# A change to a kernel

A Trainium2 kernel in raw Bass. Each change is traced through the code before it is run; then its result is given, and at the end why.

## The inputs

The reference program's inputs, by name, type and shape:

~~~text
x: float32 [4, 256, 128]
ctx_1024: float32 [4, 256, 128]
L0_xattn_Wq: float32 [128, 128]
L0_xattn_bq: float32 [128]
L0_xattn_Wk: float32 [128, 128]
L0_xattn_bk: float32 [128]
L0_xattn_Wv: float32 [128, 128]
L0_xattn_bv: float32 [128]
L0_xattn_Wo: float32 [128, 128]
L0_xattn_bo: float32 [128]
L0_ffn_W_exp: float32 [128, 512]
L0_ffn_b_exp: float32 [512]
L0_ffn_up_weights: float32 [9, 256, 2, 2]
L0_ffn_up_bias: float32 [512]
L0_ffn_down_weights: float32 [9, 256, 2, 2]
L0_ffn_W_con: float32 [512, 128]
L0_ffn_b_con: float32 [128]
L0_ffn_down_bias: float32 [128]
L1_xattn_Wq: float32 [128, 128]
L1_xattn_bq: float32 [128]
L1_xattn_Wk: float32 [128, 128]
L1_xattn_bk: float32 [128]
L1_xattn_Wv: float32 [128, 128]
L1_xattn_bv: float32 [128]
L1_xattn_Wo: float32 [128, 128]
L1_xattn_bo: float32 [128]
L1_ffn_input_ids: int32 [2, 64]
L1_ffn_gate_w: float32 [16, 128]
L1_ffn_gate_b: float32 [16]
L1_ffn_w13: float32 [16, 128, 128]
L1_ffn_w2: float32 [16, 128, 64]
L1_ffn_w13_s: float32 [128, 128]
L1_ffn_w2_s: float32 [128, 64]
~~~

## The kernel

This version passes the check below. Parts that the changes do not touch are left out, as marked.

~~~python
import concourse.bass as bass
from concourse import mybir
from contextlib import ExitStack
BATCH, SEQ, D = 4, 256, 128
TOK = BATCH * SEQ
HEADS, DH = 16, 8
PAIRS = HEADS // 2
CH = 512
NCH = TOK // CH
LAYERS = 2
UPL = 2 * BATCH
TERMS_Q = (0, 0, 0, 1, 1, 2)
TERMS_K = (0, 1, 2, 0, 1, 0)
SHIFT = DH * len(TERMS_Q)
HID = 512
BLK = HID // D
EDGE = 254
INTER = 64
EXPERTS = 16
EPAIRS = EXPERTS // 2
TOPK = 4
ROUTE_SCALE = 2.5
EPS = 1e-5
SCALE = DH ** -0.5
EXP_LN = "natural_log_exp_and_others"
GELU = "gelu_and_others"
SILU = "silu_and_others"
BQ, BK, BO, BCON, BDOWN, BUP = 0, 2, 4, 6, 7, 8
def build_program(nc, xT, ctxT, wqkv, woq, cols, mix, bv, gate_b, wexp, wcon, eup, edn, gu, gus, w2p, w2s,
                  gwT, consts, sel, fixed, outT):
    f32, bf16, u16, u32 = mybir.dt.float32, mybir.dt.bfloat16, mybir.dt.uint16, mybir.dt.uint32
    ACT, ALU, AX = mybir.ActivationFunctionType, mybir.AluOpType, mybir.AxisListType
    bounce = nc.dram_tensor("bounce", [4 * LAYERS, len(TERMS_Q), D, CH], bf16).ap()
    with ExitStack() as ctx:
        def sb(name, shape, dt=f32):
            return ctx.enter_context(nc.sbuf_tensor(name, shape, dt))
        def pb(name, shape):
            return ctx.enter_context(nc.psum_tensor(name, shape, f32))
        def sem(name):
            return ctx.enter_context(nc.semaphore(name))
# ... lines 41 to 43 left out
        xn = sb("xn", [D, TOK])
# ... lines 45 to 52 left out
        K = sb("K", [D, 2, PAIRS, TOK], bf16)
        Q = sb("Q", [D, PAIRS, TOK], bf16)
        V = sb("V", [D, 2 * BATCH, HEADS, 32])
        terms = sb("terms", [D, 2, 3, CH], bf16)
        rest = sb("rest", [D, 2, CH])
        P = sb("P", [D, 4, 2, 2, SEQ])
# ... lines 59 to 64 left out
        sq = sb("sq", [D, 2, CH])
# ... lines 66 to 91 left out
        SB = pb("SB", [D, 2, 2, CH])
        MB = pb("MB", [D, 2, CH])
        OB = pb("OB", [D, CH])
        GB = pb("GB", [D, CH])
# ... lines 96 to 99 left out
        eps_set, k_zero0, k_zero1, v_ones, comb_zero = (sem(n) for n in (
            "eps_set", "k_zero0", "k_zero1", "v_ones", "comb_zero"))
        gb_made, gb_read = sem("gb_made"), sem("gb_read")
        squared, rstd_done, xn_done = sem("squared"), sem("rstd_done"), sem("xn_done")
        k_projected, k_read, split_done = (sem(n) for n in ("k_projected", "k_read", "split_done"))
        bounced = [sem(f"bounced{m}") for m in range(4 * LAYERS)]
# ... lines 106 to 114 left out
        gate_mm, silu_done, prod_done, hid_done = sem("gate_mm"), sem("silu_done"), sem("prod_done"), sem("hid_done")
        hid_used, moe_added = sem("hid_used"), sem("moe_added")
        dve_self, pool_self = sem("dve_self"), sem("pool_self")
        stored = sem("stored")
        def chunk(c):
            return slice(c * CH, (c + 1) * CH)
        PROJ = [(0, 1, 0), (0, 0, 0), (0, 1, 1), (0, 0, 1), (1, 1, 0), (1, 0, 0), (1, 1, 1), (1, 0, 1)]
        NORM = [(0, 0), (0, 1), (1, 0), (2, 0), (1, 1), (2, 1), (3, 0), (3, 1)]
        def unit(U):
            l, u = divmod(U, UPL)
            return l, u // 2, u % 2
        def queries(b):
            return slice(b * SEQ, (b + 1) * SEQ)
        UNITS = LAYERS * UPL
        def maxima(U, *which):
            return [("maximum", U, i) for i in which]
        EXTRA = {
            0: {(0, "late"): [("stack", 3)]},
            1: {(3, "late"): [("fw", 0)]},
            2: {(1, "late"): [("fw", 1)], (3, "late"): [("fw", 2)]},
            3: {(3, "late"): [("fw", 3)]},
            4: {(1, "late"): [("project", 4), ("stack", 4)], (3, "late"): [("out", 0, 0)]},
            5: {(0, "early"): [("centre", 2)], (1, "early"): [("average", 2)], (1, "late"): [("normed", 2)], (2, "late"): [("up", 0)],
                (3, "late"): [("down", 0)]},
            6: {(0, "early"): [("centre", 3)], (1, "early"): [("average", 3)], (1, "late"): [("normed", 3)], (2, "late"): [("project", 5), ("stack", 5)],
                (3, "late"): [("values", 0)]},
            7: {(0, "late"): [("project", 6)]},
            8: {(0, "early"): [("centre", 4)], (1, "early"): [("average", 4)], (1, "late"): [("normed", 4)], (2, "late"): [("up", 1)],
                (3, "late"): [("down", 1)]},
            9: {(0, "early"): [("centre", 5)], (1, "early"): [("average", 5)], (1, "late"): [("normed", 5)], (2, "late"): [("project", 7)],
                (3, "late"): [("values", 1)]},
            10: {(0, "late"): [("stack", 7)]},
            11: {(0, "late"): maxima(12, 0, 1, 2, 3), (1, "late"): maxima(12, 4, 5, 6, 7) + [("turn", 12)],
                 (2, "late"): maxima(13, 0, 1, 2, 3), (3, "late"): maxima(13, 4, 5, 6, 7)},
            12: {(2, "late"): [("out", 1, 0)]},
            13: {(0, "early"): [("centre", 6)], (1, "early"): [("average", 6)], (1, "late"): [("normed", 6)], (2, "late"): [("logits", 0)]},
            14: {(2, "late"): [("comb", 0)]},
        }
        PLAN = {(U, k): [] for U in range(UNITS + 1) for k in range(-1, 4)}
        for U in range(UNITS):
            extra = EXTRA.get(U, {})
            later = U + 2 if U + 2 < UNITS and U + 2 not in (8, 9, 12, 13) else None
            for k in range(4):
                m = maxima(later, 2 * k, 2 * k + 1) if later else []
                steps = PLAN[U, k]
                steps += m[0:1] + extra.get((k, "early"), [])
                if k == 1 and U and U not in (8, 12):
                    steps += [("weighted", U - 1, 1)]
                if k == 3:
                    steps += [("weighted", U, 0)]
                steps += m[1:]
                if k == 0 and U + 1 < UNITS and U + 1 not in (8, 12):
                    steps += [("turn", U + 1)]
                if k == 2 and U and U not in (8, 12):
                    steps += [("invert", U - 1)]
                steps += extra.get((k, "late"), [])
        ALL = range(8)
        PLAN[0, -1] = maxima(0, *ALL) + [("turn", 0)] + maxima(1, *ALL)
        PLAN[8, -1] = [("weighted", 7, 1), ("invert", 7)] + maxima(8, *ALL) + \
            [("turn", 8)] + maxima(9, 0, 1) + [("out", 0, 1, (0,))] + maxima(9, 2) + [("out", 0, 1, (1,))] + \
            maxima(9, 3) + [("out", 0, 1, (2,))] + maxima(9, 4) + [("out", 0, 1, (3,)), ("stack", 6)] + \
            maxima(9, 5, 6, 7)
        PLAN[12, -1] = [("weighted", 11, 1), ("invert", 11)]
        PLAN[UNITS, -1] = [("weighted", UNITS - 1, 1), ("invert", UNITS - 1)]
        def up_at(c):
            return next(point[0] for point, steps in PLAN.items() if ("up", c) in steps)
        def do_plan(engine_steps, pair=None):
            for (U, k), steps in PLAN.items():
                if pair and U < UNITS and k >= 0:
                    pair(U, k)
                for step, *args in steps:
                    if step in engine_steps:
                        engine_steps[step](*args)
        gb_no = {}
        block = ctx.enter_context(nc.Block())
        @block.tensor
        def _(pe):
            CENTRE, MEAN, EYE = (cst[:, i, :] for i in range(3))
            def mm(out, lhsT, rhs, start=True, stop=True):
                return nc.tensor.matmul(out, lhsT, rhs, start=start, stop=stop)
            def take_gb(*step):
                if gb_no:
                    pe.wait_ge(gb_read, len(gb_no))
                gb_no[step] = len(gb_no) + 1
            def centre(n):
                s, c = NORM[n]
                take_gb("centre", n)
                if s == 0:
                    pe.wait_ge(x_in[c], 16)
                    pe.wait_ge(cst_in, 16)
                mm(GB[:, :], CENTRE, x[:, chunk(c)]).then_inc(gb_made, 1)
            def average(n):
                s, c = NORM[n]
                take_gb("average", n)
                pe.wait_ge(squared, n + 1)
                mm(GB[:, :], MEAN, sq[:, c, :]).then_inc(gb_made, 1)
            def project_first_keys(c):
                if c == 0:
                    pe.wait_ge(wqkv_in, 16)
                else:
                    pe.wait_ge(k_read, 1)
                pe.wait_ge(cx_in[c], 16)
                mm(OB[:, :], w_qkv[:, 0, 1, :], cx[:, chunk(c)]).then_inc(k_projected, 1)
            def project(m):
                l, is_k, c = PROJ[m]
                take_gb("project", m)
                if not is_k:
                    pe.wait_ge(xn_done, NORM.index((2 * l, c)) + 1)
                src = cx if is_k else xn
                mm(GB[:, :], w_qkv[:, l, is_k, :], src[:, chunk(c)]).then_inc(gb_made, 1)
            def value_products(bank, l, c):
                for t in range(4):
                    at = c * CH + t * D
                    last = mm(bank[:, D * t:D * t + D], cx[:, at:at + D], w_qkv[:, l, 2, :])
                return last
            def next_values(c):
                take_gb("values", c)
                value_products(GB, 1, c).then_inc(gb_made, 1)
            def maxima(U, i):
                l, b, g = unit(U)
                k, qt = divmod(i, 2)
                p = 4 * g + k
                if i == 0 and U % 4 == 0:
                    c = b // 2
                    pe.wait_ge(stacked[PROJ.index((l, 1, c))], 2 * 16)
                    pe.wait_ge(stacked[PROJ.index((l, 0, c))], (2 + 2 * l) * 16)
                    if U == 0:
                        pe.wait_ge(fixed_in, 4 * 16)
                        pe.wait_ge(k_zero0, 2)
                    if U == 4:
                        pe.wait_ge(k_zero1, 2)
                if 8 * U + i >= 2:
                    pe.wait_ge(max_red, 8 * U + i - 1)
                elif i == 0:
                    pe.wait_ge(v_done, 2)
                q0 = b * SEQ + qt * D
                mm(MB[:, i % 2, :].rearrange("p (h s) -> p h s", h=2), Q[:, p, q0:q0 + D],
                   K[:, :, p, queries(b)]).then_inc(max_mm, 1)
            def turn(U):
                take_gb("turn", U)
                pe.wait_ge(max_red, 8 * (U + 1))
                for qt in range(2):
                    last = mm(GB[0:8, D * qt:D * qt + D], nm[:, U % 2, qt, :], EYE)
                last.then_inc(gb_made, 1)
            def scores(U, k):
                l, b, g = unit(U)
# ... lines 261 to 271 left out
            ups = []
            def weighted(U, half):
                l, b, g = unit(U)
                pe.wait_ge(exp_done, 4 * U + 2 * half + 2)
# ... lines 276 to 286 left out
            def out_project(l, c, parts=range(4)):
                for i in parts:
                    if i == 0:
                        take_gb("out", l, c)
                        pe.wait_ge(attn_done, UPL * l + 4 * c + 4)
                        if l == 0 and c == 0:
                            pe.wait_ge(wo_in, 16)
                    last = mm(GB[:, :], w_o[:, l, i, :], attn[:, i, chunk(c)], start=i == 0, stop=i == 3)
                    if i == 3:
                        last.then_inc(gb_made, 1)
            def fw(step):
                take_gb("fw", step)
                if step == 0:
                    pe.wait_ge(fw_pool, 1)
                    for b in range(BLK):
                        last = mm(GB[:, D * b:D * b + D], e_up[:, b, EDGE - D:EDGE], w_exp[:, b, 0:D])
                elif step == 1:
                    for b in range(BLK):
                        last = mm(GB[:, b:b + 1], e_up[:, b, EDGE - D:EDGE], w_exp[:, b, D:D + 1])
                elif step == 2:
                    pe.wait_ge(fw_pool, 2)
                    for b in range(BLK):
                        last = mm(GB[:, D * b:D * b + D], e_dn[:, b, EDGE - D:EDGE], w_con[:, b, :])
                else:
                    pe.wait_ge(fw_pool, 3)
                    for b in range(BLK):
                        last = mm(GB[:, D * b:D * b + D], g_up[:, b, 0:D], EYE)
                last.then_inc(gb_made, 1)
            def up(c):
                take_gb("up", c)
                pe.wait_ge(xn_done, NORM.index((1, c)) + 1)
                pe.wait_ge(o_copied, up_at(c))
                for k in range(BLK):
                    if k >= 2:
                        pe.wait_ge(gelu_done, 3 * c + k - 1)
                    mm((OB, GB)[k % 2][:, :], w_up[:, k, :], xn[:, chunk(c)])\
                        .then_inc(up_mm if k < BLK - 1 else gb_made, 1)
                ups.append(c)
            def down(c):
                take_gb("down", c)
                pe.wait_ge(gelu_done, 3 * c + 3)
                for k in range(BLK):
                    last = mm(GB[:, :], w_dn[:, k, :], attn[:, k, chunk(c)], start=k == 0, stop=k == BLK - 1)
                last.then_inc(gb_made, 1)
            def router_logits(c):
                take_gb("logits", c)
                pe.wait_ge(moe_in, 7 * 16)
                pe.wait_ge(xn_done, NORM.index((3, c)) + 1)
                for t in range(4):
                    at = c * CH + t * D
                    last = mm(GB[:, 16 * t:16 * t + 16], xn[:, at:at + D], w_g[:, :])
                last.then_inc(gb_made, 1)
            def turn_weights(c):
                take_gb("comb", c)
                pe.wait_ge(comb_done, c + 1)
                for t in range(4):
                    last = mm(GB[0:16, D * t:D * t + D], route[:, 6 + c, t, :], EYE)
                last.then_inc(gb_made, 1)
            steps = {"centre": centre, "average": average, "project": project, "values": next_values,
                     "out": out_project, "fw": fw, "up": up, "down": down, "logits": router_logits,
                     "comb": turn_weights, "maximum": maxima, "turn": turn, "weighted": weighted}
            centre(0)
            project_first_keys(0)
            average(0)
            project(1)
            project_first_keys(1)
            centre(1)
            for c in range(NCH):
                value_products(MB[:, c, :], 0, c).then_inc(v_mm, 1)
            average(1)
            project(3)
            pe.wait_ge(k_read, 2)
            do_plan(steps, scores)
            beside = {0: (out_project, 1, 1), 1: (centre, 7), 2: (average, 7), 3: (router_logits, 1), 6: (turn_weights, 1)}
            pe.wait_ge(exp_done, 4 * UPL * LAYERS)
            pe.wait_ge(max_red, 8 * UPL * LAYERS)
            for c in range(NCH):
                pe.wait_ge(combT_done, 2 * (c + 1))
                def down_product(e):
                    i = (EPAIRS + 1) * c + e
                    rows = D if e < EPAIRS else INTER
                    if i == 0:
                        pe.wait_ge(o_copied, UPL * LAYERS)
                    if e == 0 and c:
                        pe.wait_ge(moe_added, c)
                    if e < EPAIRS:
                        pe.wait_ge(hid_done, EPAIRS * c + e + 1)
                    else:
                        pe.wait_ge(prod_done, i + 1)
                    w = w_2[:, e, :] if e < EPAIRS else w_2s[INTER:D, :]
                    mm(OB[:, :], w, hid_t[D - rows:D, i % 2, :], start=e == 0, stop=e == EPAIRS).then_inc(hid_used, 1)
                for e in range(EPAIRS + 1):
# ... lines 379 to 382 left out
                    for j in range(2 if e < EPAIRS else 1):
                        w = w_gu[:, e, j, :] if e < EPAIRS else w_gus[:, :]
                        last = mm(SB[:, i % 2, j, :], w, xn[:, chunk(c)])
                    if e < EPAIRS:
                        last = mm(MB[:, i % 2, :], selt[:, e, :], combT[:, c, :])
                    last.then_inc(gate_mm, 1)
                    if c == 0 and e in beside:
                        step, *args = beside[e]
                        step(*args)
                    if e:
# ... lines 393 to 395 left out
        def _(sp):
            def send_terms(m):
                is_k = PROJ[m][1]
                sp.wait_ge(split_done, m + 1)
                t = terms[:, m % 2, :, :]
                if is_k:
                    parts = ((0, 3, t), (3, 5, t[:, 0:2, :]), (5, 6, t[:, 0:1, :]))
                else:
                    parts = ((0, 3, t[:, 0:1, :].broadcast_to([D, 3, CH])),
                             (3, 5, t[:, 1:2, :].broadcast_to([D, 2, CH])), (5, 6, t[:, 2:3, :]))
                for t0, t1, src in parts:
                    sp.dma_start(bounce[m, t0:t1, :, :].rearrange("t r n -> r t n"), src).then_inc(bounced[m], 16)
            def stack(m):
                l, is_k, c = PROJ[m]
                sp.wait_ge(bounced[m], 48)
                if l:
                    sp.wait_ge(scored, 4 * 4 * (c + 1))
                for hh in range(2):
                    dst = K[64 * hh:64 * hh + SHIFT, hh, :, chunk(c)] if is_k \
                        else Q[64 * hh:64 * hh + SHIFT, :, chunk(c)]
                    src = bounce[m, :, 64 * hh:64 * hh + 64, :].rearrange("t (d p) n -> t d p n", d=DH)
                    sp.dma_start(dst, src).then_inc(stacked[m], 16)
                if l and not is_k:
                    for hh in range(2):
                        sp.dma_start(Q[64 * hh + SHIFT:64 * hh + SHIFT + 2, :, chunk(c)].bitcast(u16),
                                     fixed[1, 0:PAIRS * CH].rearrange("(p n) -> p n", p=PAIRS)
                                     .partition_broadcast(2)).then_inc(stacked[m], 16)
            def shift_rows(U):
                l, b, g = unit(U)
                sp.wait_ge(gb_read, gb_no["turn", U])
                for hh in range(2):
                    for t in range(2):
                        row = 64 * hh + SHIFT + t
                        sp.dma_start(Q[row:row + 1, 4 * g:4 * g + 4, queries(b)], nmT[4 * hh:4 * hh + 4, U % 2, t, :])\
                            .then_inc(shift_in[U % 2], 16)
            sp.dma_start(x[:, chunk(0)], xT[:, chunk(0)]).then_inc(x_in[0], 16)
            sp.dma_start(cx[:, chunk(0)], ctxT[:, chunk(0)]).then_inc(cx_in[0], 16)
            sp.dma_start(x[:, chunk(1)], xT[:, chunk(1)]).then_inc(x_in[1], 16)
            sp.dma_start(cx[:, chunk(1)], ctxT[:, chunk(1)]).then_inc(cx_in[1], 16)
            for hh in range(2):
                sp.dma_start(K[64 * hh + SHIFT:64 * hh + 64, hh, :, :].bitcast(u16),
                             fixed[0].rearrange("(p n) -> p n", p=PAIRS).partition_broadcast(64 - SHIFT))\
                    .then_inc(fixed_in, 16)
                sp.dma_start(Q[64 * hh + SHIFT:64 * hh + 64, :, :].bitcast(u16),
                             fixed[1].rearrange("(p n) -> p n", p=PAIRS).partition_broadcast(64 - SHIFT))\
                    .then_inc(fixed_in, 16)
            sp.dma_start(bvb[:, :, :], bv.rearrange("l d -> (l d)").partition_broadcast(D)).then_inc(bv_in, 16)
            send_terms(0)
            send_terms(1)
            stack(0)
            stack(1)
            send_terms(2)
            stack(2)
            send_terms(3)
            do_plan({"project": send_terms, "stack": stack, "turn": shift_rows})
            for c in range(NCH):
                sp.wait_ge(moe_added, c + 1)
                sp.dma_start(outT[:, chunk(c)], x[:, chunk(c)]).then_inc(stored, 16)
            sp.wait_ge(stored, 16 * NCH)
        @block.gpsimd
        def _(pool):
            steps = [0]
            def link(ins):
                steps[0] += 1
                ins.then_inc(pool_self, 1)
                pool.wait_ge(pool_self, steps[0])
            for hh in range(2):
                nc.gpsimd.memset(K[64 - 64 * hh:128 - 64 * hh, hh, :, chunk(1)].bitcast(u32), 0).then_inc(k_zero1, 1)
                pool.wait_ge(k_zero1, hh + 1)
            nc.gpsimd.memset(V[:, :, :, DH:32], 1.0).then_inc(v_ones, 1)
            pool.wait_ge(v_ones, 1)
            nc.gpsimd.memset(combT[:, :, :].bitcast(u32), 0).then_inc(comb_zero, 1)
            pool.wait_ge(comb_zero, 1)
            pool.wait_ge(stacked[1], 2 * 16)
            for dst, src in ((e_up[:, :, :], eup), (e_dn[:, :, :], edn), (mixc[:, :, :, :, :], mix),
# ... lines 471 to 489 left out
            def mix_blocks(k, low, dst, src, n):
                s4 = src.rearrange("p (h l) n -> p h l n", h=2)
                d4 = dst.rearrange("p (h l) n -> p h l n", h=2)
                for i, t in ((0, mix_a), (1, mix_b)):
                    s = s4[:, :, i:i + 1, :] if low else s4[:, i:i + 1, :, :]
                    t4 = t[:, :, 0:n].rearrange("p (h l) n -> p h l n", h=2)
                    cc = mixc[:, k, :, :, i:i + 1].broadcast_to([D, 2, 2, n])
                    ins = nc.gpsimd.tensor_tensor(t4, s.broadcast_to([D, 2, 2, n]), cc, ALU.mult)
                    link(ins)
                return nc.gpsimd.tensor_tensor(d4, mix_a[:, :, 0:n].rearrange("p (h l) n -> p h l n", h=2),
                                               mix_b[:, :, 0:n].rearrange("p (h l) n -> p h l n", h=2), ALU.add)
            link(mix_blocks(2, False, w_con[:, :, :], w_con[:, :, :], D))
            mix_blocks(3, True, w_con[:, :, :], w_con[:, :, :], D).then_inc(fw_pool, 1)
            def normalise(U):
                l, b, g = unit(U)
                pool.wait_ge(o_rinv, U + 1)
                if l and U % 4 == 0:
                    pool.wait_ge(gb_read, gb_no["down", b // 2])
                nc.gpsimd.tensor_tensor(attn[:, 2 * g:2 * g + 2, queries(b)],
                                        o_raw[:, U % 2, :].rearrange("p (h q) -> p h q", h=2),
                                        rinv[:, U % 2, :].rearrange("p (h q) -> p h q", h=2),
                                        ALU.mult).then_inc(attn_done, 1)
            def load_experts():
                for dst, src in ((w_gu[:, :, :, :], gu), (w_2[:, :, :], w2p), (w_gus[:, :], gus), (w_2s[INTER:D, :], w2s),
                                 (w_g[:, :], gwT), (selt[:, :, :].bitcast(u16), sel),
                                 (gbb[:, :], gate_b.partition_broadcast(D))):
                    pool.dma_start(dst, src).then_inc(moe_in, 16)
            def mix_up():
                pool.wait_ge(gb_read, gb_no["fw", 1])
                pool.wait_ge(fw_pool, 2)
                link(mix_blocks(0, True, g_up[:, :, :], g_up[:, :, :], D + 1))
                mix_blocks(1, False, g_up[:, :, :], g_up[:, :, :], D + 1).then_inc(fw_pool, 1)
            def after_weighted(U, half):
                if half:
                    normalise(U)
                    if U == 1:
                        mix_up()
                        load_experts()
            do_plan({"weighted": after_weighted})
        @block.scalar
        def _(act):
            act.dma_start(cst[:, :, :], consts).then_inc(cst_in, 16)
            act.dma_start(w_qkv[:, :, :, :], wqkv).then_inc(wqkv_in, 16)
            act.dma_start(col[:, :], cols).then_inc(col_in, 16)
            def square(n):
                c = NORM[n][1]
                act.wait_ge(gb_read, gb_no["centre", n])
                nc.scalar.activation(sq[:, c, :], xn[:, chunk(c)], ACT.Square).then_inc(squared, 1)
            def rstd_of(n):
                c = NORM[n][1]
                act.wait_ge(gb_made, gb_no["average", n])
                nc.scalar.activation(rstd[:, c, :], GB[:, :], ACT.Ln, bias=eps[:, 0:1]).then_inc(gb_read, 1)
                act.wait_ge(gb_read, gb_no["average", n])
                nc.scalar.activation(rstd[:, c, :], rstd[:, c, :], ACT.Exp, scale=-0.5).then_inc(rstd_done, 1)
            def exps(U, k):
                i = 4 * U + k
                act.wait_ge(scored, i + 1)
                if i >= 4:
                    act.wait_ge(pv_done, (i - 4) // 2 + 1)
                nc.scalar.activation(P[:, i % 4, :, :, :].rearrange("p k h q -> p (k h q)"),
                                     SB[:, i % 2, :, :].rearrange("p k n -> p (k n)"),
                                     ACT.Exp, scale=SCALE).then_inc(exp_done, 1)
            def invert(U):
                act.wait_ge(spread, U + 1)
                if U >= 2:
                    act.wait_ge(attn_done, U - 1)
                nc.scalar.activation(o_raw[:, U % 2, :], OB[:, :], ACT.Copy).then_inc(o_copied, 1)
                nc.scalar.activation(rinv[:, U % 2, :], sums[:, U % 2, :], ACT.Ln).then_inc(o_logged, 1)
                act.wait_ge(o_logged, U + 1)
                nc.scalar.activation(rinv[:, U % 2, :], rinv[:, U % 2, :], ACT.Exp, scale=-1.0).then_inc(o_rinv, 1)
            def gelu(c):
                act.preload_act_table_set(GELU)
                for k in range(BLK):
                    if k < BLK - 1:
                        act.wait_ge(up_mm, 3 * c + k + 1)
                    else:
                        act.wait_ge(gb_made, gb_no["up", c])
                    nc.scalar.activation(attn[:, k, chunk(c)], (OB, GB)[k % 2][:, :], ACT.Gelu,
                                         bias=b_up[:, k:k + 1]).then_inc(gelu_done if k < BLK - 1 else gb_read, 1)
                act.preload_act_table_set(EXP_LN)
            def router_exp(c):
                act.wait_ge(gb_made, gb_no["logits", c])
                nc.scalar.activation(route[:, c, :, :], GB[:, 0:64].rearrange("p (t e) -> p t e", e=EXPERTS),
                                     ACT.Exp, scale=-1.0).then_inc(gb_read, 1)
            steps = {"centre": square, "average": rstd_of, "up": gelu, "logits": router_exp,
                     "invert": invert}
            act.preload_act_table_set(EXP_LN)
            act.wait_ge(eps_set, 1)
            square(0)
            rstd_of(0)
            square(1)
            rstd_of(1)
            do_plan(steps, exps)
            beside = {1: (square, 7), 2: (rstd_of, 7), 3: (router_exp, 1)}
            for c in range(NCH):
                for e in range(EPAIRS + 1):
                    i = (EPAIRS + 1) * c + e
                    rows = D if e < EPAIRS else INTER
                    if i == 0:
                        act.preload_act_table_set(SILU)
                    act.wait_ge(gate_mm, i + 1)
                    if i >= 2:
                        act.wait_ge(prod_done, i - 1)
                    nc.scalar.activation(gate_t[D - rows:D, i % 2, :], SB[0:rows, i % 2, 0, :], ACT.Silu).then_inc(silu_done, 1)
                    if c == 0 and e in beside:
                        step, *args = beside[e]
                        if step == rstd_of:
                            act.preload_act_table_set(EXP_LN)
                        step(*args)
                        if step == router_exp:
                            act.preload_act_table_set(SILU)
        @block.vector
        def _(dve):
            links = [0]
            def link(ins):
                links[0] += 1
                ins.then_inc(dve_self, 1)
                dve.wait_ge(dve_self, links[0])
            def split(m):
                l, is_k, c = PROJ[m]
                bank = OB if (l, is_k) == (0, 1) else GB
                bias = col[:, (BK if is_k else BQ) + l:(BK if is_k else BQ) + l + 1]
                t = terms[:, m % 2, :, :]
                r = rest[:, m % 2, :]
                if bank is OB:
                    dve.wait_ge(k_projected, c + 1)
                else:
                    dve.wait_ge(gb_made, gb_no["project", m])
                if m == 0:
                    dve.wait_ge(col_in, 16)
                if m >= 2:
                    dve.wait_ge(bounced[m - 2], 48)
                link(nc.vector.tensor_scalar(t[:, 0, :], bank[:, :], bias, None, ALU.add))
                read = nc.vector.scalar_tensor_tensor(r, bank[:, :], bias, t[:, 0, :], ALU.add, ALU.subtract)
                if bank is OB:
                    read.then_inc(k_read, 1)
                    dve.wait_ge(k_read, c + 1)
                else:
                    read.then_inc(gb_read, 1)
                    dve.wait_ge(gb_read, gb_no["project", m])
                link(nc.vector.tensor_copy(t[:, 1, :], r))
                nc.vector.tensor_tensor(t[:, 2, :], r, t[:, 1, :], ALU.subtract).then_inc(split_done, 1)
            def centred(n):
                c = NORM[n][1]
                dve.wait_ge(gb_made, gb_no["centre", n])
                nc.vector.tensor_copy(xn[:, chunk(c)], GB[:, :]).then_inc(gb_read, 1)
            def normed(n):
                c = NORM[n][1]
                dve.wait_ge(rstd_done, n + 1)
                nc.vector.tensor_tensor(xn[:, chunk(c)], xn[:, chunk(c)], rstd[:, c, :], ALU.mult).then_inc(xn_done, 1)
            def add_value_bias(l, c, bank):
                bias = bvb[:, l, :].rearrange("p (h d) -> p h d", d=DH)
                for t in range(4):
                    last = nc.vector.tensor_tensor(V[:, 4 * c + t, :, 0:DH],
                                                   bank[:, D * t:D * t + D].rearrange("p (h d) -> p h d", d=DH),
                                                   bias, ALU.add)
                return last
            def first_values(c):
                dve.wait_ge(v_mm, c + 1)
                if c == 0:
                    dve.wait_ge(bv_in, 16)
                    dve.wait_ge(v_ones, 1)
                add_value_bias(0, c, MB[:, c, :]).then_inc(v_done, 1)
            def next_values(c):
                dve.wait_ge(gb_made, gb_no["values", c])
                dve.wait_ge(pv_done, 2 * 4 * (c + 1))
                add_value_bias(1, c, GB).then_inc(gb_read, 1)
            def reduce(U, i):
                k, qt = divmod(i, 2)
                dve.wait_ge(max_mm, 8 * U + i + 1)
                nc.vector.tensor_reduce(nm[:, U % 2, qt, k:8:4], MB[:, i % 2, :].rearrange("p (h s) -> p h s", h=2),
                                        AX.X, ALU.max, negate=True).then_inc(max_red, 1)
            def split_max(U):
                dve.wait_ge(gb_made, gb_no["turn", U])
                if U >= 2:
                    dve.wait_ge(shift_in[U % 2], 64 * (U // 2))
                link(nc.vector.tensor_copy(nmT[:, U % 2, 0, :], GB[0:8, 0:SEQ]))
                nc.vector.tensor_tensor(nmT[:, U % 2, 1, :], GB[0:8, 0:SEQ], nmT[:, U % 2, 0, :],
                                        ALU.subtract).then_inc(gb_read, 1)
            def spread_sums(U):
                dve.wait_ge(pv_done, 2 * (U + 1))
                if U >= 2:
                    dve.wait_ge(attn_done, U - 1)
                nc.vector.stream_shuffle(sums[:, U % 2, :], OB[:, :], [DH] * 32).then_inc(spread, 1)
            def residual(c, bias, *step):
                dve.wait_ge(gb_made, gb_no[step])
                nc.vector.scalar_tensor_tensor(x[:, chunk(c)], GB[:, :], bias, x[:, chunk(c)],
                                               ALU.add, ALU.add).then_inc(gb_read, 1)
            def add_attention(l, c, parts=(3,)):
                if 3 in parts:
                    residual(c, col[:, BO + l:BO + l + 1], "out", l, c)
            def add_ffn(c):
                dve.wait_ge(b_built, 1)
                residual(c, b_dn[:, 0:1], "down", c)
            def fw_read(step):
                dve.wait_ge(gb_made, gb_no["fw", step])
                if step == 1:
                    dst, src = g_up[:, :, D:D + 1], GB[:, 0:BLK].unsqueeze(2)
                else:
                    dst = (g_up[:, :, 0:D], None, w_dn[:, :, :], w_up[:, :, :])[step]
                    src = GB[:, :].rearrange("p (b n) -> p b n", b=BLK)
                if step == 3:
                    nc.vector.tensor_tensor(b_dn[:, :], col[:, BCON:BCON + 1], col[:, BDOWN:BDOWN + 1], ALU.add)\
                        .then_inc(b_built, 1)
                    link(nc.vector.tensor_tensor(b_up[:, :], g_up[:, :, D:D + 1].rearrange("p b o -> p (b o)"),
                                                 col[:, BUP:BUP + BLK], ALU.add))
                nc.vector.tensor_copy(dst, src).then_inc(gb_read, 1)
            def routing(c):
                ex, sc, bi, le, ws = (route[:, i, :, :] for i in (c, 2, 3, 4, 5))
                dve.wait_ge(gb_read, gb_no["logits", c])
                link(nc.vector.tensor_scalar(ex, ex, 1.0, None, ALU.add))
                link(nc.vector.reciprocal(sc, ex))
                link(nc.vector.tensor_tensor(bi, sc, gbb[:, :].unsqueeze(1).broadcast_to([D, 4, EXPERTS]), ALU.add))
                for t in range(4):
                    ins = nc.vector.max(top[:, t, :], bi[:, t, :])
                link(ins)
                link(nc.vector.memset(top[:, :, TOPK:8], -3.0e38))
                for t in range(4):
                    ins = nc.vector.match_replace(out=le[:, t, :], in_to_replace=top[:, t, :], in_values=bi[:, t, :],
                                                  imm_value=-1.0e38)
                link(ins)
                link(nc.vector.tensor_tensor(le, le, bi, ALU.not_equal))
                link(nc.vector.tensor_tensor(ws, sc, le, ALU.mult))
                link(nc.vector.reduce_sum(rsum[:, 0, :], ws, AX.X))
                link(nc.vector.reciprocal(rsum[:, 1, :], rsum[:, 0, :]))
                nc.vector.scalar_tensor_tensor(route[:, 6 + c, :, :], ws, ROUTE_SCALE,
                                               rsum[:, 1, :].unsqueeze(2).broadcast_to([D, 4, EXPERTS]),
                                               ALU.mult, ALU.mult).then_inc(comb_done, 1)
            def weight_terms(c):
                dve.wait_ge(gb_made, gb_no["comb", c])
                dve.wait_ge(comb_zero, 1)
                link(nc.vector.tensor_copy(combT[0:16, c, :], GB[0:16, :]))
                if c:
                    dve.wait_ge(combT_done, 2 * c)
                nc.vector.tensor_tensor(crest[:, :], GB[0:16, :], combT[0:16, c, :], ALU.subtract).then_inc(gb_read, 1)
                dve.wait_ge(gb_read, gb_no["comb", c])
                link(nc.vector.tensor_copy(cterm[:, 0, :], crest[:, :]))
                link(nc.vector.tensor_tensor(cterm[:, 1, :], crest[:, :], cterm[:, 0, :], ALU.subtract))
                nc.vector.tensor_copy(combT[32:48, c, :], cterm[:, 0, :]).then_inc(combT_done, 1)
                nc.vector.tensor_copy(combT[64:80, c, :], cterm[:, 1, :]).then_inc(combT_done, 1)
            def after_weighted(U, half):
                if half:
                    spread_sums(U)
            def first_routing(c):
                dve.wait_ge(moe_in, 7 * 16)
                routing(c)
            steps = {"centre": centred, "normed": normed, "project": split, "values": next_values,
                     "out": add_attention, "fw": fw_read, "down": add_ffn, "logits": first_routing,
                     "comb": weight_terms, "maximum": reduce, "turn": split_max, "weighted": after_weighted}
            nc.vector.memset(eps[:, :], EPS).then_inc(eps_set, 1)
            for hh in range(2):
                nc.vector.memset(K[64 - 64 * hh:128 - 64 * hh, hh, :, chunk(0)].bitcast(u32), 0).then_inc(k_zero0, 1)
            centred(0)
            split(0)
            normed(0)
            split(1)
            split(2)
            centred(1)
            for c in range(NCH):
                first_values(c)
            normed(1)
            split(3)
            do_plan(steps)
            beside = {0: (add_attention, 1, 1), 1: (centred, 7), 2: (normed, 7), 3: (routing, 1), 6: (weight_terms, 1)}
            for c in range(NCH):
                for e in range(EPAIRS + 1):
                    i = (EPAIRS + 1) * c + e
                    dve.wait_ge(silu_done, i + 1)
                    if i >= 2:
                        dve.wait_ge(hid_used, i - 1)
                    rows = slice(0 if e < EPAIRS else INTER, D)
                    dst, j = (prod_t, 1) if e < EPAIRS else (hid_t, 0)
                    nc.vector.tensor_tensor(dst[rows, i % 2, :], SB[rows, i % 2, j, :], gate_t[rows, i % 2, :],
                                            ALU.mult).then_inc(prod_done, 1)
                    if e < EPAIRS:
                        dve.wait_ge(prod_done, i + 1)
                        nc.vector.tensor_tensor(hid_t[:, i % 2, :], MB[:, i % 2, :], prod_t[:, i % 2, :],
                                                ALU.mult).then_inc(hid_done, 1)
                    if c == 0 and e in beside:
                        step, *args = beside[e]
                        step(*args)
                dve.wait_ge(hid_used, (EPAIRS + 1) * (c + 1))
                nc.vector.tensor_tensor(x[:, chunk(c)], OB[:, :], x[:, chunk(c)], ALU.add).then_inc(moe_added, 1)
_ORDER = ["xT", "ctxT", "wqkv", "woq", "cols", "mix", "bv", "gate_b", "wexp", "wcon", "eup", "edn", "gu", "gus",
          "w2p", "w2s", "gwT", "consts", "sel", "fixed"]
def _layout(inp):
# ... lines 776 to 782 left out
    for l in range(LAYERS):
        q, k, v = (f[f"L{l}_xattn_W{n}"] for n in "qkv")
        if l == 0:
            q, k, v = q.T, k.T, v.T
        ws.append(np.stack([q[:, perm], k[:, perm], v], 1))
    out["wqkv"] = np.stack(ws, 1)
    wo = np.zeros((4, 32, LAYERS, 4, D), np.float32)
    for l in range(LAYERS):
# ... lines 791 to 796 left out
    vec += list(f["L0_ffn_up_bias"].reshape(BLK, D))
    out["cols"] = np.stack(vec, 1)
    up, dn = f["L0_ffn_up_weights"], f["L0_ffn_down_weights"]
    up7, dn7 = (w[7].reshape(2, D, 2, 2) for w in (up, dn))
    up8, dn8 = (w[8].reshape(2, D, 2, 2) for w in (up, dn))
    out["mix"] = np.stack([up7.transpose(1, 0, 2, 3), up8.transpose(1, 2, 0, 3),
                           dn8.transpose(1, 3, 0, 2), dn7.transpose(1, 0, 3, 2)], 1)
    out["bv"] = np.stack([f["L0_xattn_bv"], f["L1_xattn_bv"]])
    out["gate_b"] = f["L1_ffn_gate_b"]
    out["wexp"] = np.concatenate([f["L0_ffn_W_exp"].T, f["L0_ffn_b_exp"][:, None]], 1)\
# ... lines 807 to 834 left out
def kernel(**inputs):
    import numpy as np
    import concourse.bacc as bacc
    from concourse.bass_utils import run_bass_kernel_spmd
    nc = bacc.Bacc("TRN2", target_bir_lowering=False, num_devices=1)
    arrays = _layout(inputs)
    args = [nc.dram_tensor(n, arrays[n].shape, mybir.dt.from_np(arrays[n].dtype), kind="ExternalInput").ap()
            for n in _ORDER]
    args.append(nc.dram_tensor("outT", (D, TOK), mybir.dt.float32, kind="ExternalOutput").ap())
    build_program(nc, *args)
    r = run_bass_kernel_spmd(nc, [arrays], core_ids=[0])
    return np.ascontiguousarray(np.asarray(r.results[0]["outT"]).T).reshape(BATCH, SEQ, D)
~~~

## The check

Each version is built for the chip and then run in the instruction-level simulator with its race detector on. The run must end, and the outputs must be finite and agree with the reference within bounds. A version can fail by a data race, a semaphore race, a deadlock, NaN or inf, wrong values, a read of memory that it has not written, or a refusal by the build. The simulator fills memory that was never written with NaN and refuses most reads of bytes that still belong to an earlier tile.

## Change 1, to the kernel above

~~~diff
--- before.py
+++ after.py
@@ -133,22 +133,24 @@
             1: {(3, "late"): [("fw", 0)]},
             2: {(1, "late"): [("fw", 1)], (3, "late"): [("fw", 2)]},
             3: {(3, "late"): [("fw", 3)]},
-            4: {(1, "late"): [("project", 4), ("stack", 4)], (3, "late"): [("out", 0, 0)]},
-            5: {(0, "early"): [("centre", 2)], (1, "early"): [("average", 2)], (1, "late"): [("normed", 2)], (2, "late"): [("up", 0)],
-                (3, "late"): [("down", 0)]},
-            6: {(0, "early"): [("centre", 3)], (1, "early"): [("average", 3)], (1, "late"): [("normed", 3)], (2, "late"): [("project", 5), ("stack", 5)],
-                (3, "late"): [("values", 0)]},
+            4: {(3, "late"): [("out", 0, 0)]},
+            5: {(0, "early"): [("centre", 2)], (1, "early"): [("average", 2)], (1, "late"): [("normed", 2)],
+                (2, "late"): [("up", 0)], (3, "late"): [("down", 0)]},
+            6: {(0, "early"): [("centre", 3)], (1, "early"): [("average", 3)],
+                (1, "late"): [("normed", 3), ("project", 4)],
+                (2, "late"): [("project", 5), ("stack", 4), ("stack", 5)], (3, "late"): [("values", 0)]},
             7: {(0, "late"): [("project", 6)]},
-            8: {(0, "early"): [("centre", 4)], (1, "early"): [("average", 4)], (1, "late"): [("normed", 4)], (2, "late"): [("up", 1)],
-                (3, "late"): [("down", 1)]},
-            9: {(0, "early"): [("centre", 5)], (1, "early"): [("average", 5)], (1, "late"): [("normed", 5)], (2, "late"): [("project", 7)],
-                (3, "late"): [("values", 1)]},
+            8: {(0, "early"): maxima(9, 5, 6) + [("centre", 4)], (1, "early"): maxima(9, 7) + [("average", 4)],
+                (1, "late"): [("normed", 4)], (2, "late"): [("up", 1)], (3, "late"): [("down", 1)]},
+            9: {(0, "early"): [("centre", 5)], (1, "early"): [("average", 5)], (1, "late"): [("normed", 5)],
+                (2, "late"): [("project", 7)], (3, "late"): [("values", 1)]},
             10: {(0, "late"): [("stack", 7)]},
-            11: {(0, "late"): maxima(12, 0, 1, 2, 3), (1, "late"): maxima(12, 4, 5, 6, 7) + [("turn", 12)],
+            11: {(0, "late"): maxima(12, 0, 1, 2, 3), (1, "early"): maxima(12, 4, 5, 6, 7), (1, "late"): [("turn", 12)],
                  (2, "late"): maxima(13, 0, 1, 2, 3), (3, "late"): maxima(13, 4, 5, 6, 7)},
             12: {(2, "late"): [("out", 1, 0)]},
-            13: {(0, "early"): [("centre", 6)], (1, "early"): [("average", 6)], (1, "late"): [("normed", 6)], (2, "late"): [("logits", 0)]},
-            14: {(2, "late"): [("comb", 0)]},
+            13: {(0, "early"): [("centre", 6)], (1, "early"): [("average", 6)], (1, "late"): [("normed", 6)],
+                 (2, "late"): [("logits", 0)]},
+            14: {(0, "late"): [("routing", 0)], (3, "late"): [("comb", 0)]},
         }
         PLAN = {(U, k): [] for U in range(UNITS + 1) for k in range(-1, 4)}
         for U in range(UNITS):
@@ -169,11 +171,12 @@
                     steps += [("invert", U - 1)]
                 steps += extra.get((k, "late"), [])
         ALL = range(8)
-        PLAN[0, -1] = maxima(0, *ALL) + [("turn", 0)] + maxima(1, *ALL)
-        PLAN[8, -1] = [("weighted", 7, 1), ("invert", 7)] + maxima(8, *ALL) + \
-            [("turn", 8)] + maxima(9, 0, 1) + [("out", 0, 1, (0,))] + maxima(9, 2) + [("out", 0, 1, (1,))] + \
-            maxima(9, 3) + [("out", 0, 1, (2,))] + maxima(9, 4) + [("out", 0, 1, (3,)), ("stack", 6)] + \
-            maxima(9, 5, 6, 7)
+        PLAN[0, -1] = maxima(0, *ALL) + [("turn", 0), ("project", 3)] + maxima(1, *ALL)
+        PLAN[8, -1] = [("weighted", 7, 1), ("invert", 7)] + maxima(8, *ALL) + [("turn", 8)] + maxima(9, 0, 1) + \
+            [("out", 0, 1, (0,))] + maxima(9, 2) + [("out", 0, 1, (1,))] + maxima(9, 3) + \
+            [("out", 0, 1, (2,))] + maxima(9, 4) + [("out", 0, 1, (3,)), ("stack", 6)]
+        PLAN[8, 0].remove(("turn", 9))
+        PLAN[8, 1].append(("turn", 9))
         PLAN[12, -1] = [("weighted", 11, 1), ("invert", 11)]
         PLAN[UNITS, -1] = [("weighted", UNITS - 1, 1), ("invert", UNITS - 1)]
         def up_at(c):
@@ -354,7 +357,6 @@
             for c in range(NCH):
                 value_products(MB[:, c, :], 0, c).then_inc(v_mm, 1)
             average(1)
-            project(3)
             pe.wait_ge(k_read, 2)
             do_plan(steps, scores)
             beside = {0: (out_project, 1, 1), 1: (centre, 7), 2: (average, 7), 3: (router_logits, 1), 6: (turn_weights, 1)}
@@ -446,7 +448,6 @@
             stack(1)
             send_terms(2)
             stack(2)
-            send_terms(3)
             do_plan({"project": send_terms, "stack": stack, "turn": shift_rows})
             for c in range(NCH):
                 sp.wait_ge(moe_added, c + 1)
@@ -533,8 +534,9 @@
             act.dma_start(col[:, :], cols).then_inc(col_in, 16)
             def square(n):
                 c = NORM[n][1]
-                act.wait_ge(gb_read, gb_no["centre", n])
-                nc.scalar.activation(sq[:, c, :], xn[:, chunk(c)], ACT.Square).then_inc(squared, 1)
+                act.wait_ge(gb_made, gb_no["centre", n])
+                nc.scalar.activation(sq[:, c, :], GB[:, :], ACT.Square).then_inc(squared, 1)
+                nc.scalar.activation(xn[:, chunk(c)], GB[:, :], ACT.Copy).then_inc(gb_read, 1)
             def rstd_of(n):
                 c = NORM[n][1]
                 act.wait_ge(gb_made, gb_no["average", n])
@@ -629,10 +631,6 @@
                     dve.wait_ge(gb_read, gb_no["project", m])
                 link(nc.vector.tensor_copy(t[:, 1, :], r))
                 nc.vector.tensor_tensor(t[:, 2, :], r, t[:, 1, :], ALU.subtract).then_inc(split_done, 1)
-            def centred(n):
-                c = NORM[n][1]
-                dve.wait_ge(gb_made, gb_no["centre", n])
-                nc.vector.tensor_copy(xn[:, chunk(c)], GB[:, :]).then_inc(gb_read, 1)
             def normed(n):
                 c = NORM[n][1]
                 dve.wait_ge(rstd_done, n + 1)
@@ -733,24 +731,21 @@
             def first_routing(c):
                 dve.wait_ge(moe_in, 7 * 16)
                 routing(c)
-            steps = {"centre": centred, "normed": normed, "project": split, "values": next_values,
-                     "out": add_attention, "fw": fw_read, "down": add_ffn, "logits": first_routing,
+            steps = {"normed": normed, "project": split, "values": next_values,
+                     "out": add_attention, "fw": fw_read, "down": add_ffn, "routing": first_routing,
                      "comb": weight_terms, "maximum": reduce, "turn": split_max, "weighted": after_weighted}
             nc.vector.memset(eps[:, :], EPS).then_inc(eps_set, 1)
             for hh in range(2):
                 nc.vector.memset(K[64 - 64 * hh:128 - 64 * hh, hh, :, chunk(0)].bitcast(u32), 0).then_inc(k_zero0, 1)
-            centred(0)
             split(0)
             normed(0)
             split(1)
             split(2)
-            centred(1)
             for c in range(NCH):
                 first_values(c)
             normed(1)
-            split(3)
             do_plan(steps)
-            beside = {0: (add_attention, 1, 1), 1: (centred, 7), 2: (normed, 7), 3: (routing, 1), 6: (weight_terms, 1)}
+            beside = {0: (add_attention, 1, 1), 2: (normed, 7), 3: (routing, 1), 6: (weight_terms, 1)}
             for c in range(NCH):
                 for e in range(EPAIRS + 1):
                     i = (EPAIRS + 1) * c + e
~~~

### Trace

1. The hunks, in order.
 - EXTRA: `project 4` and `stack 4` move from unit 4 to unit 6. Maxima 9,5..7 go into unit 8's "early" lists. Unit 11's maxima 12,4..7 become "early". A new step `routing 0` sits at (14,0) and `comb 0` moves to (14,3). These touch GB, MB, `terms`, `max_mm`, `max_red`, `route`.
 - PLAN: `project 3` enters `PLAN[0,-1]`. `PLAN[8,-1]` loses maxima 9,5..7. `turn 9` moves from (8,0) to the end of (8,1).
 - PE and SP prologues: `project(3)` and `send_terms(3)` are dropped.
 - ACT `square`: reads GB twice, writes `sq` and `xn`, increments `squared` and `gb_read`.
 - DVE: `centred` is gone from the prologue, the plan and `beside`; `split(3)` leaves the prologue; `routing` gets its own key.

2. `project 4` at unit 6. Does layer 1's K for chunk 0 still arrive before its readers? At (6,1) PE runs `project(4)` and DVE `split(4)`, which waits `bounced[2]` at 48. SP at (6,2) runs `send_terms(5)`, `stack(4)`, `stack(5)`. `stack(4)` waits `bounced[4]` at 48 and `scored` at 16, which covers units 0..3, the layer 0 readers of chunk 0. The first layer 1 reader is `maxima(8, 0)`, which waits `stacked[4]` at 32 and `stacked[5]` at 64. `split(6)` in unit 7 waits `bounced[4]` before it reuses `terms` slot 0. This move is ordered.

3. `project 3` in `PLAN[0,-1]`. PE now runs maxima 0,0..7, `turn 0`, `project 3`, maxima 1. DVE runs `normed(1)` and then the same plan order, so `xn_done` at 2 is reached before PE needs it. `split(3)` waits `bounced[1]`. SP runs `shift_rows(0)` and then `send_terms(3)`; `shift_rows(0)` waits for `gb_read` of turn 0, which depends on nothing from project 3. `stack 3` at (0,0) comes after. No cycle.

4. `square`. Who orders the two GB reads against PE's next write of GB? `gb_read` is on the Copy, the later of two ACT instructions. The Trainium skill's ScalarE notes call its queue strict FIFO, and its PSUM page says an increment attached to an engine instruction fires on completion. At (5,0) the next GB user is `turn 6`, which waits only `gb_read`, so there the Square's read is covered by FIFO order alone; `average` also waits `squared, n + 1`. The residual doubt is whether the race detector credits that FIFO order.

5. The `xn` write moved from DVE to ACT. Does `normed` see the Copy's result? `normed(n)` waits `rstd_done`, which follows `gb_made` of average n, whose `take_gb` waited the Copy's `gb_read`. For WAR, take n=2 on chunk 0: `normed(0)` gave `xn_done` 1, `project(1)` waited for it, and PE reached `centre(2)` later. For n=4 the link is `project(3)`, for n=3 `up(0)`, for n=5 `up(1)`, for n=6 `project(5)`, for n=7 `project(7)`. The chain holds each time. `ACT.Copy` from PSUM to fp32 SBUF is a form that `invert` also uses, and both units may touch those memories.

6. `routing 0`. ACT's `router_exp(0)` at (13,2) increments `gb_read`; DVE's `routing(0)` at (14,0) waits `gb_no["logits", 0]`; PE's `turn_weights(0)` at (14,3) waits `comb_done` at 1. `gb_no` gets the logits key on PE at (13,2). Ordered.

7. Unit 8's maxima. The builder does
 `later = U + 2 if U + 2 < UNITS and U + 2 not in (8, 9, 12, 13) else None`.
 For U=8 that gives 10, which is below 16 and not excluded. At k=0, `m = maxima(10, 0, 1)`. The list is built by
 `steps += m[0:1] + extra.get((k, "early"), [])`
 so (8,0) begins: maximum 10,0; maximum 9,5; maximum 9,6; centre 4; weighted 8,... only at k=3; then maximum 10,1. Nothing reorders this afterwards; the `.remove` takes out only `turn 9`.
 Is maximum 10,0 before maximum 9,5 harmless? The semaphores count in the order 8U+i.

8. Values for that trip. Maxima done when PE enters (8,0): units 0..8 give 72. `PLAN[8,-1]` adds 9,0..4, giving 77. Units 6 and 7 had `later` = None (8 and 9 are excluded), so no others were issued. Thus `max_mm` and `max_red` can reach 77 at most.
 PE at maximum 10,0 runs
 `if 8 * U + i >= 2: pe.wait_ge(max_red, 8 * U + i - 1)`
 with 80+0-1 = 79. The value is 77. The missing two increments would come from `reduce(9, 5)` and `reduce(9, 6)`.

9. Can DVE supply them? DVE follows the same plan, so its next maximum is `reduce(10, 0)`, which runs `dve.wait_ge(max_mm, 8 * U + i + 1)` = 81. `max_mm` stands at 77. Even a DVE that skipped ahead would find `max_mm` short of 78 for `reduce(9, 5)`, since PE has not issued that matmul. PE needs 79 from DVE, DVE needs 81 from PE. No other engine increments `max_red` or `max_mm` in the printed code. The left-out lines hold the end of `scores`; a maximum is produced only by `maxima`.

10. Is this met in other units? In unit 11, `later` is 13, excluded, so `m` is empty: (11,0) late 12,0..3, (11,1) early 12,4..7, then `turn 12`, then 13. That is in count order. At (8,1) the same inversion appears again (10,2 ahead of 9,7), past the point of the stall. `turn 9` itself would wait `max_red` at 80, also behind the stall.

11. Weighing. Steps 2, 3, 5 and 6 close on semaphores. Step 4 rests on ACT's FIFO order, with a small doubt about how it is judged. Steps 7 to 9 are certain on any schedule: PE stops before maximum 10,0 at `max_red` 77 of 79, and DVE stops at `max_mm` 77 of 81. SP, ACT and Pool then run dry behind them. The forecast is a deadlock at the start of unit 8.

Verdict before the run: it deadlocks (chance of passing: 2 in 100).

### Result

The version deadlocked.

~~~text
DeadlockException: Deadlock detected!
simulate(): machine quiescent with 39 timeline(s) still parked — deadlock:
  core 0 I-1453: parked on SemWait { wait: SyncWait { sync_type: semaphore, id: 118, ant_name: Some("gb_read"), wait_mode: sem_ge_imm, wait_value: Some(34), wait_reg: None }, receive_overhead_ns: 0 }
  core 0 I-1591: parked on SemWait { wait: SyncWait { sync_type: semaphore, id: 153, ant_name: Some("o_rinv"), wait_mode: sem_ge_imm, wait_value: Some(9), wait_reg: None }, receive_overhead_ns: 8 }
  core 0 I-1795: parked on SemWait { wait: SyncWait { sync_type: semaphore, id: 117, ant_name: Some("gb_made"), wait_mode: sem_ge_imm, wait_value: Some(32), wait_reg: None }, receive_overhead_ns: 8 }
  core 0 I-2363: parked on SemWait { wait: SyncWait { sync_type: semaphore, id: 143, ant_name: Some("max_mm"), wait_mode: sem_ge_imm, wait_value: Some(81), wait_reg: None }, receive_overhead_ns: 7 }
[cut]
~~~

## Trying a fix

Steps 7 to 10 found it. max_mm 81 is DVE at reduce(10, 0); gb_read 34 is SP at turn 9, gb_made 32 ACT at centre 4, o_rinv 9 Pool at unit 8. PE's line is cut. All three remaining unit 9 maxima must precede maximum 10,0.

~~~diff
--- before.py
+++ after.py
@@ -141,5 +141,5 @@
                 (2, "late"): [("project", 5), ("stack", 4), ("stack", 5)], (3, "late"): [("values", 0)]},
             7: {(0, "late"): [("project", 6)]},
-            8: {(0, "early"): maxima(9, 5, 6) + [("centre", 4)], (1, "early"): maxima(9, 7) + [("average", 4)],
+            8: {(0, "early"): [("centre", 4)], (1, "early"): [("average", 4)],
                 (1, "late"): [("normed", 4)], (2, "late"): [("up", 1)], (3, "late"): [("down", 1)]},
             9: {(0, "early"): [("centre", 5)], (1, "early"): [("average", 5)], (1, "late"): [("normed", 5)],
@@ -176,4 +176,5 @@
             [("out", 0, 1, (0,))] + maxima(9, 2) + [("out", 0, 1, (1,))] + maxima(9, 3) + \
             [("out", 0, 1, (2,))] + maxima(9, 4) + [("out", 0, 1, (3,)), ("stack", 6)]
+        PLAN[8, 0][:0] = maxima(9, 5, 6, 7)
         PLAN[8, 0].remove(("turn", 9))
         PLAN[8, 1].append(("turn", 9))
~~~

Unit 8 now starts with maxima 9,5..7, bringing the count from 77 to 80 before 10,0; PE and DVE share that order. `turn 9` stays at (8,1), after count 80 and before unit 9's maxima reuse its `nm` slot. The stall may have hidden faults in the later `routing 0`, `comb 0` or `centre 7`, but their waits close. The remaining risk is the race detector's view of Square before Copy, and the left-out lines of `scores`. Chance of passing: 88 in 100.

The patched version passed the check.

The run confirms that the moved maxima cure the deadlock, and it shows no second fault; the patched version was not run on a chip. All of 9,5..7 now come ahead of maximum 10,0. The patch gives up the change's place for 9,7 at (8,1), and 9,5 and 9,6 no longer follow 10,0. `turn 9` stays at (8,1). The printed lists show no other place to mend.

## Why change 1 failed

The deciding rule comes from the code: PE and DVE compute their waits for a maximum from `8 * U + i`, so the plan has to issue maxima in that order. Before the change 9,5..7 ended `PLAN[8, -1]`, which kept them ahead of everything that `m[0:1]` puts into (8,0). A chip would hang too, since these semaphore waits cannot be satisfied; not run.

The trace in hindsight. The forecast was right. Steps 7 to 9 decided it, and their counts recount correctly. Step 10's 9,7 behind 10,2 and its 80 for `turn 9` also hold. Step 4 names the wrong page for the strict FIFO queue: the statement stands on the Trainium skill's PSUM and TensorE pages. Its "waits only `gb_read`" is also incomplete: `turn(6)` waits `max_red` at 56 too, though that does not order ACT's read. The patched version keeps that `square` and passes, which closes step 4's doubt for the checker only. Step 9 excluded increments in the left-out end of `scores` by inference; the parked wait agrees. The trace named no second fault, and the run showed none.

To carry over. When steps in a generated plan move between lists and their waits compute a count from the step's number, expand the final list order at each moved place, prepended items included, and check that the numbers still rise by one.
